# A change to a kernel

A Trainium2 kernel in raw Bass. Each change is traced through the code before it is run; then its result is given, and at the end why.

## The inputs

From the reference program:

~~~python
kernel_name = 'mk_pixart_seq_d1_seqx_r4_915f68'
~~~

The reference program's inputs, by name, type and shape:

~~~text
x: float32 [4, 512, 256]
cond_1024: float32 [4, 256]
ctx_768: float32 [4, 512, 192]
L0_xcond_ln1_w: float32 [256]
L0_xcond_ln1_b: float32 [256]
L0_xcond_g1_w: float32 [256, 256]
L0_xcond_g1_b: float32 [256]
L0_xcond_b1_w: float32 [256, 256]
L0_xcond_b1_b: float32 [256]
L0_xcond_ln2_w: float32 [256]
L0_xcond_ln2_b: float32 [256]
L0_xcond_g2_w: float32 [256, 256]
L0_xcond_g2_b: float32 [256]
L0_xcond_b2_w: float32 [256, 256]
L0_xcond_b2_b: float32 [256]
L0_xcond_sa_wq: float32 [256, 1024]
L0_xcond_sa_wkv: float32 [256, 2048]
L0_xcond_sa_wo: float32 [1024, 256]
L0_xcond_sa_bo: float32 [256]
L0_xcond_ca_lnc_w: float32 [192]
L0_xcond_ca_lnc_b: float32 [192]
L0_xcond_ca_wq: float32 [256, 1024]
L0_xcond_ca_wkv: float32 [192, 2048]
L0_xcond_ca_wo: float32 [1024, 256]
L0_xcond_ca_bo: float32 [256]
L0_xcond_ff_w1: float32 [256, 1024]
L0_xcond_ff_b1: float32 [1024]
L0_xcond_ff_w2: float32 [1024, 256]
L0_xcond_ff_b2: float32 [256]
~~~

## The kernel

This version passes the check below. Parts that the changes do not touch are left out, as marked.

~~~python
import concourse.bass as bass
from concourse import mybir
from contextlib import ExitStack
F32 = mybir.dt.float32
F32R = mybir.dt.float32r
ALU = mybir.AluOpType
ACT = mybir.ActivationFunctionType
AX = mybir.AxisListType
NB = 4
N = 512
TT = N // 128
D = 256
KT = D // 128
DC = 192
CK = DC // KT
DH = 64
H = 16
NP = H // 2
FF = 4 * D
FT = FF // 128
EPS = 1e-5
QKV = 3 * 128
WQKV = KT * QKV
WPACK = WQKV + D
PAIRS = 2 * NP * NB
QUADS = PAIRS // 2
FIRST = -4
JOBS = 2 * QUADS
SCALE = DH ** -0.5
LOADS = (5, 7)
def build(nc, x_d, ctx_d, pack_d, cond_d, ada_d, cols_d, ctxln_d, rows_d, w1_d, w2_d, rope_d, out_d):
    stack = ExitStack()
    with stack:
        attention_only = ExitStack()
        def sb(name, shape, dt=F32, where=stack):
            return where.enter_context(nc.sbuf_tensor(name, shape, dt))
        def sem(name):
            return stack.enter_context(nc.semaphore(name))
# ... lines 39 to 57 left out
        def asb(name, shape, dt=F32):
            return sb(name, shape, dt, attention_only)
# ... lines 60 to 84 left out
        w1_lo = sb("w1_lo", [128, KT, FF], F32R)
        w2_hi = sb("w2_hi", [128, FT, D], F32R)
        w2_lo = sb("w2_lo", [128, FT, D], F32R)
        w1_raw = sb("w1_raw", [128, KT, FF])
        w2_raw = sb("w2_raw", [128, FT, D])
        hid = sb("hid", [128, 4, N])
        hid_hi = sb("hid_hi", [128, 4, N], F32R)
        hid_lo = sb("hid_lo", [128, 4, N], F32R)
        ada_w = probs[:, 0:2, :, :].rearrange("p m k d -> p (m k d)")\
            .rearrange("p (m k d) -> p m k d", m=4, k=KT)
        rope_rows = acc[:, 0, 0, 0:2 * TT * 32].rearrange("p (s t f) -> p s t f", s=2, t=TT)
        y = z.rearrange("p t d -> p (t d)").rearrange("p (r n) -> p r n", r=2)
        raw_qk = lo.bitcast(F32)
        ps = stack.enter_context(nc.psum_tensor("ps", [128, 8, N], F32))
        def sum_ps(g):
            return ps[:, 6 if g == PAIRS - 1 else 0, :]
        av_ps = ps[:, 1, :]
        job_ps = (ps[:, 3, :], ps[:, 4, :])
        side_ps = (ps[:, 5, :], ps[:, 6, :])
        last_ps = (ps[:, 7, :], ps[:, 6, :])
        def ln_ps(n, r):
            return ps[:, (6 if n >= LAST - 1 else 2, 7)[r], :]
        def score_ps(i):
            return ps[:, 2 * (i % 2):2 * (i % 2) + 2, :]
        def peak_ps(i):
            return ps[:, 4 + 2 * (i % 2):6 + 2 * (i % 2), :]
        ada_in = sem("ada_in")
        ada2_in = sem("ada2_in")
# ... lines 113 to 136 left out
        rotated = sem("rotated")
# ... lines 138 to 144 left out
        v_kept = sem("v_kept")
# ... lines 146 to 160 left out
        ffw_loaded = sem("ffw_loaded")
        ffw2_loaded = sem("ffw2_loaded")
        ffw_high = sem("ffw_high")
        ffw_split = sem("ffw_split")
# ... lines 165 to 171 left out
        X, C = 0, 1
# ... lines 173 to 175 left out
        order += [(X, b, 1) for b in range(NB)]
        LAST = len(order) - 1
        def norm_of(kind, sublayer, b):
            return NB + b if kind == C else (b, 2 * NB + b, 3 * NB + b)[sublayer]
        norm_at = {n: (2 * n - 5, 2 * n - 5, 2 * n - 5, True) for n in range(1, NB)}
        for b in range(NB):
            norm_at[norm_of(C, 0, b)] = (5 + 4 * b, 6 + 4 * b, 7 + 4 * b, False)
            p = QUADS - 5 + 2 * b
            norm_at[norm_of(X, 1, b)] = (p, p, p, True)
        norm_at[norm_of(X, 2, 0)] = (PAIRS - 5, PAIRS - 4, PAIRS - 3, False)
        norm_at[norm_of(X, 2, 1)] = (PAIRS - 3, PAIRS - 2, PAIRS - 1, False)
        norm_at[norm_of(X, 2, 2)] = (PAIRS - 1, None, None, False)
        stats_in = {at[0]: n for n, at in norm_at.items()}
        rows_in_period = {at[1]: n for n, at in norm_at.items()}
        turned_in = {at[2]: n for n, at in norm_at.items()}
        low_in = {at[2] + 1: n for n, at in norm_at.items() if at[2]}
        bias_in = {at[0] + 3: n for n, at in norm_at.items() if at[1] is not None and order[n][0] == X}
        STATS = 2 * TT + 1
        STEPS = 6
        ADA_STEPS = 4 * KT
        split_in = {8 * w + dp: (w + 1, m) for w in range(NP - 1) for m, dp in enumerate((3, 4, 6, 9))}
        def source(n):
            kind, b, _ = order[n]
            return (x[:, b, :, :], 128) if kind == X else (ctx_in[:, :, :], CK)
        def quad(u):
            w, b = divmod(u, NB)
            return w, b, w // (NP // 2)
        def is_pair(g):
            return 0 <= g < PAIRS
        def is_quad(u):
            return 0 <= u < QUADS
        def is_job(j):
            return 0 <= j < JOBS
        def loads_until(w):
            return 16 * sum(LOADS[i // (NP // 2)] for i in range(w + 1))
        def refine_rstd(eng, n):
            eng.wait_ge(ln_guess, 2 * n + 2)
            eng.tensor_tensor(newton[:, :], rstd[:, :], rstd[:, :], ALU.mult).then_inc(ln_newton, 1)
            eng.wait_ge(ln_newton, STEPS * n + 1)
            eng.tensor_tensor(newton[:, :], newton[:, :], var_eps[:, :], ALU.mult).then_inc(ln_newton, 1)
            eng.wait_ge(ln_newton, STEPS * n + 2)
            eng.tensor_scalar(newton[:, :], newton[:, :], -0.5, 1.5, ALU.mult, ALU.add).then_inc(ln_newton, 1)
            eng.wait_ge(ln_newton, STEPS * n + 3)
            eng.tensor_tensor(rstd[:, :], newton[:, :], rstd[:, :], ALU.mult).then_inc(ln_newton, 1)
            eng.wait_ge(ln_newton, STEPS * n + 4)
            eng.tensor_tensor(newton[:, :], mean_var[:, :, 0], rstd[:, :], ALU.mult).then_inc(ln_newton, 1)
            eng.wait_ge(ln_newton, STEPS * n + 5)
            eng.tensor_scalar(centre[:, :], newton[:, :], -1.0, None, ALU.mult).then_inc(ln_newton, 1)
        def norm_split(eng, n, r):
            kind, b, _ = order[n]
            rows = source(n)[1]
            high, low = (xn_hi, xn_lo) if kind == X else (ctx_hi, ctx_lo)
            eng.wait_ge(ln_scaled, 2 * n + r + 1)
            eng.tensor_tensor(low[0:rows, b, r, :], y[0:rows, r, :], high[0:rows, b, r, :], ALU.subtract)\
               .then_inc(ln_split, 1)
        def low_weights(eng, w, m):
            eng.wait_ge(w_high, 4 * w + m + 1)
            if m < 2:
                for kt in range(KT):
                    c = slice(kt * D, (kt + 1) * D)
                    split = eng.tensor_tensor(w_lo[:, m, c].rearrange("p (e a f) -> p e a f", e=2, a=4),
                                              w_raw[:, m, c].rearrange("p (a e f) -> p e a f", e=2, a=4),
                                              w_hi[:, m, c].rearrange("p (e a f) -> p e a f", e=2, a=4),
                                              ALU.subtract)
                split.then_inc(w_split, 1)
            else:
                eng.tensor_tensor(w_lo[:, m, :], w_raw[:, m, :], w_hi[:, m, :], ALU.subtract)\
                   .then_inc(w_split, 1)
        block = stack.enter_context(nc.Block())
        @block.sync
        def _(sp):
# ... lines 247 to 266 left out
            def load_ctx(b):
                sp.dma_start(ctx_in[:, :, :], ctx_d[b].rearrange("(t p) d -> p t d", p=128)).then_inc(ctx_loaded, 16)
            def land(j):
                u, k = divmod(j, 2)
                sp.wait_ge(rotated, 2 * j + 1)
                for a in range(2):
                    g = 2 * u + a
                    if g >= 4:
                        sp.wait_ge(scored, 4 * (g - 4) + 4)
                    for e in range(2):
                        if a == 0 and e == 1:
                            sp.wait_ge(rotated, 2 * j + 2)
                        for h in range(2):
                            rows = DH * h + 32 * e
# ... lines 281 to 283 left out
            def land_max(g):
                sp.wait_ge(maxed, 4 * g + 4)
                if g == 0:
                    sp.wait_ge(const_ready, 6)
                else:
                    sp.wait_ge(scored, 4 * (g - 1) + 4)
                for h in range(2):
                    sp.dma_start(max_rows[DH * h:DH * h + 1, :].bitcast(F32), neg_max[:, g % 2, h, :])\
                      .then_inc(max_landed, 16)
            sp.dma_start(x[:, 0, :, :], x_d[0].rearrange("(t p) d -> p t d", p=128)).then_inc(x_in[0], 16)
            load_weights(0)
            for b in range(1, NB):
                sp.dma_start(x[:, b, :, :], x_d[b].rearrange("(t p) d -> p t d", p=128)).then_inc(x_in[b], 16)
            load_ctx(0)
            for p in range(FIRST, PAIRS):
                if is_pair(p + 1):
                    land_max(p + 1)
                if is_job(p + 4):
                    land(p + 4)
                if p % 8 == 1 and p // 8 < NP - 1:
                    w = p // 8
                    sp.wait_ge(w_split, 4 * w + 4)
                    load_weights(w + 1)
                n = rows_in_period.get(p)
                if n is not None and order[n][0] == C and order[n][1] + 1 < NB:
                    sp.wait_ge(ln_rows, TT * (n + 1))
                    load_ctx(order[n][1] + 1)
                if p == PAIRS - 6:
                    sp.wait_ge(w_split, 4 * NP)
                    sp.dma_start(w1_raw[:, :, :], w1_d).then_inc(ffw_loaded, 16)
            sp.wait_ge(rotated, 2 * JOBS)
            sp.dma_start(w2_raw[:, :, :], w2_d).then_inc(ffw2_loaded, 16)
            for b in range(NB):
                sp.wait_ge(y_added, b + 1)
                sp.dma_start(out_d[b].rearrange("(t p) d -> p t d", p=128), x[:, b, :, :]).then_inc(stored, 16)
            sp.wait_ge(stored, 16 * NB)
        @block.gpsimd
        def _(pool):
            pool.memset(ident[:, :], 0.0).then_inc(const_ready, 1)
            pool.memset(zero[:, :], 0.0).then_inc(const_ready, 1)
            pool.memset(pick[:, :].bitcast(F32), 1.0).then_inc(const_ready, 1)
# ... lines 325 to 342 left out
            def rotate(j):
                pool.wait_ge(roped, 2 * j + 2)
                if j > 0:
                    pool.wait_ge(landed, 128 * j)
                else:
                    pool.wait_ge(rope_turned, 1)
                pool.tensor_tensor(eo[:, 0, :], tmp[:, 0, 0, :], tmp[:, 1, 1, :], ALU.subtract).then_inc(rotated, 1)
                pool.tensor_tensor(eo[:, 1, :], tmp[:, 0, 1, :], tmp[:, 1, 0, :], ALU.add).then_inc(rotated, 1)
            def add_bias(n):
                b = order[n][1]
                sublayer = sum(1 for kind, _, _ in order[:n] if kind == X) // NB
                pool.wait_ge(ln_rows, TT * (n + 1))
                pool.tensor_tensor(x[:, b, :, :], x[:, b, :, :],
                                   bias_rows[:, sublayer, :].unsqueeze(1).broadcast_to([128, TT, D]),
                                   ALU.add).then_inc(biased, 1)
            def period(p):
                if p in low_in:
                    norm_split(pool, low_in[p], 0)
                    norm_split(pool, low_in[p], 1)
                if is_pair(p):
                    add_probs(p, 1)
                    add_probs(p, 2)
                n = stats_in.get(p)
                if n is not None and norm_at[n][3]:
                    refine_rstd(pool, n)
                if is_pair(p):
                    add_probs(p, 3)
                if n is not None and not norm_at[n][3]:
                    refine_rstd(pool, n)
                if p in split_in:
                    low_weights(pool, *split_in[p])
                if p in bias_in:
                    add_bias(bias_in[p])
                if is_job(p + 4):
                    rotate(p + 4)
            pool.wait_ge(rows_in, 16)
            add_bias(0)
            for p in range(FIRST, PAIRS):
                period(p)
            for n in (LAST - 2, LAST - 1, LAST):
                norm_split(pool, n, 0)
                norm_split(pool, n, 1)
                add_bias(n)
        @block.scalar
        def _(act):
            act.preload_act_table_set("natural_log_exp_and_others")
            act.dma_start(cond[:, :, :], cond_d).then_inc(ada_in, 16)
            act.dma_start(ada_w[:, 0:2, :, :], ada_d[:, 0:2]).then_inc(ada_in, 16)
            act.dma_start(cols[:, :], cols_d).then_inc(cols_in, 16)
# ... lines 392 to 396 left out
            def guess_rstd(n):
                act.wait_ge(ln_step, STATS * (n + 1))
                act.activation(rstd[:, :], var_eps[:, :], ACT.Ln).then_inc(ln_guess, 1)
                act.wait_ge(ln_guess, 2 * n + 1)
                act.activation(rstd[:, :], rstd[:, :], ACT.Exp, scale=-0.5).then_inc(ln_guess, 1)
            def norm_rows(n):
                src, rows = source(n)
                act.wait_ge(ln_newton, STEPS * (n + 1))
                if n > 0:
                    act.wait_ge(ln_split, 2 * n)
                for tt in range(TT):
                    act.activation(z[:, tt, 0:KT * rows], src[:, tt, :], ACT.Identity, bias=centre[:, tt:tt + 1],
                                   scale=rstd[:, tt:tt + 1]).then_inc(ln_rows, 1)
            def norm(n, r):
                kind, b, ada = order[n]
                rows = source(n)[1]
                act.wait_ge(ln_turned, 2 * n + 2)
                if kind == X:
                    scale, shift = ada_scale[:, ada, r, b:b + 1], ada_shift[:, ada, r, b:b + 1]
                else:
                    scale, shift = ctx_ln[:, 0, r:r + 1], ctx_ln[:, 1, r:r + 1]
                high = (xn_hi if kind == X else ctx_hi)[0:rows, b, r, :]
                turned_rows = ln_ps(n, r)[0:rows, :]
                act.activation(y[0:rows, r, :], turned_rows, ACT.Identity, bias=shift, scale=scale)
                act.activation(high, turned_rows, ACT.Identity, bias=shift, scale=scale).then_inc(ln_scaled, 1)
            def split_weights(w, m):
                act.wait_ge(w_loaded, loads_until(w))
                if w > 0:
                    last = NB * w - 1
                    if m == 0:
                        act.wait_ge(projected, 4 * last + 2)
                    elif m == 1:
                        act.wait_ge(projected, 4 * last + 4)
                    elif m == 2:
                        act.wait_ge(v_projected, 2 * last + 2)
                    else:
                        act.wait_ge(o_projected, 2 * last + 2)
                if m < 2:
                    for kt in range(KT):
                        c = slice(kt * D, (kt + 1) * D)
                        copied = act.copy(w_hi[:, m, c].rearrange("p (e a f) -> p e a f", e=2, a=4),
                                          w_raw[:, m, c].rearrange("p (a e f) -> p e a f", e=2, a=4))
                    copied.then_inc(w_high, 1)
                else:
                    act.copy(w_hi[:, m, :], w_raw[:, m, :]).then_inc(w_high, 1)
            def exp(g, i):
                act.wait_ge(scored, 4 * g + i + 1)
                if g > 0:
                    act.wait_ge(averaged, 4 * (g - 1) + i + 1)
                    act.wait_ge(added, 3 * (g - 1) + max(i, 1))
                act.activation(probs[:, i, :, :], score_ps(i), ACT.Exp, scale=SCALE).then_inc(exped, 1)
            def guess_inverse(g):
                act.wait_ge(summed, g + 1)
                if g > 0:
                    act.wait_ge(inverted, g)
                act.activation(inv[:, :], sum_ps(g), ACT.Ln).then_inc(logged, 1)
                act.wait_ge(logged, g + 1)
                act.activation(inv[:, :], inv[:, :], ACT.Exp, scale=-1.0).then_inc(guessed, 1)
            def high_qk(g):
                act.wait_ge(landed, 128 * (2 * (g // 2) + 2))
                if g >= 2:
                    act.wait_ge(scored, 4 * (g - 2) + 4)
                act.copy(hi[:, g % 2, :, :], raw_qk[:, g % 4, :, :]).then_inc(qk_high, 1)
            def keep_av(g):
                act.wait_ge(averaged, 4 * g + 4)
                if g > 0:
                    act.wait_ge(o_ready, g)
                act.copy(av[:, :], av_ps).then_inc(av_kept, 1)
            def high_o(g):
                act.wait_ge(o_ready, g + 1)
                if g >= 2:
                    act.wait_ge(o_projected, 2 * (g // 2))
                act.copy(o_hi[:, g % 2, :], sum_ps(g)).then_inc(o_high, 1)
            def keep_v(u, r):
                act.wait_ge(v_projected, 2 * u + r + 1)
                if u >= 2:
                    act.wait_ge(averaged, 4 * (2 * u - 3) + 4)
                act.copy(v[:, u % 2, 2 * r:2 * r + 2, :],
                         side_ps[r].rearrange("p (t d) -> p t d", t=2)).then_inc(v_kept, 1)
            def split_ffw(m, c):
                cut = slice(c * N, (c + 1) * N)
                if m == 0:
                    act.wait_ge(v_projected, 2 * QUADS)
                    act.wait_ge(ffw_loaded, 16)
                    high, raw = w1_hi.rearrange("p k f -> p (k f)"), w1_raw.rearrange("p k f -> p (k f)")
                else:
                    act.wait_ge(ffw2_loaded, 16)
                    high, raw = w2_hi.rearrange("p k f -> p (k f)"), w2_raw.rearrange("p k f -> p (k f)")
                act.copy(high[:, cut], raw[:, cut]).then_inc(ffw_high, 1)
            def period(p):
                u = p // 2
                if is_pair(p):
                    for i in range(TT):
                        exp(p, i)
                if is_pair(p - 1):
                    guess_inverse(p - 1)
                if is_pair(p + 2):
                    high_qk(p + 2)
                if p in split_in:
                    split_weights(*split_in[p])
                n = stats_in.get(p)
                at_once = n is not None and norm_at[n][3]
                if at_once:
                    guess_rstd(n)
                    norm_rows(n)
                if is_pair(p - 1):
                    high_o(p - 1)
                if is_pair(p):
                    keep_av(p)
                if n is not None and not at_once:
                    guess_rstd(n)
                turned = turned_in.get(p)
                turned_late = turned is not None and norm_at[turned][3]
                if turned is not None and not turned_late:
                    norm(turned, 0)
                    norm(turned, 1)
                if p % 2 == 1 and is_quad(u + 1):
                    keep_v(u + 1, 0)
                if turned_late:
                    norm(turned, 0)
                if p % 2 == 1 and is_quad(u + 1):
                    keep_v(u + 1, 1)
                if turned_late:
                    norm(turned, 1)
                n = rows_in_period.get(p)
                if n is not None and not norm_at[n][3]:
                    norm_rows(n)
                if p in (PAIRS - 2, PAIRS - 1):
                    for c in range(4):
                        split_ffw(p - PAIRS + 2, c)
            split_weights(0, 0)
            act.wait_ge(rope_in, 32)
            for s in range(2):
                act.copy(eo[:, s, :].rearrange("p (t h f) -> p t h f", t=TT, h=4),
                         rope_rows[:, s, :, :].unsqueeze(2).broadcast_to([128, TT, 4, 32])).then_inc(rope_wide, 1)
            act.wait_ge(rope_turned, 1)
            act.copy(rope[:, :, :], ps[:, 5:7, :]).then_inc(rope_kept, 1)
            split_weights(0, 1)
            guess_rstd(0)
            norm_rows(0)
            act.wait_ge(cols_in, 32)
            act.wait_ge(ada_step, ADA_STEPS)
            norm(0, 0)
            norm(0, 1)
            split_weights(0, 2)
            split_weights(0, 3)
            act.wait_ge(ada_step, 2 * ADA_STEPS)
            for p in range(FIRST, PAIRS):
                period(p)
            def gelu(b, f):
                act.wait_ge(hid_mm, 8 * b + f + 1)
                if f >= 4:
                    act.wait_ge(hid_split, 8 * b + f - 3)
                act.activation(hid[:, f % 4, :], ps[:, (f + 3) % 4, :], ACT.Gelu,
                               bias=cols[:, 8 * KT + f:8 * KT + f + 1]).then_inc(hid_ready, 1)
            norm_rows(LAST - 1)
            gelu(0, 0)
            gelu(0, 1)
            gelu(0, 2)
            act.preload_act_table_set("natural_log_exp_and_others")
            guess_inverse(PAIRS - 1)
            gelu(0, 3)
            high_o(PAIRS - 1)
            gelu(0, 4)
            gelu(0, 5)
            norm(LAST - 1, 0)
            norm(LAST - 1, 1)
            gelu(0, 6)
            gelu(0, 7)
            act.preload_act_table_set("natural_log_exp_and_others")
            guess_rstd(LAST)
            gelu(1, 0)
            norm_rows(LAST)
            for f in range(1, 5):
                gelu(1, f)
            norm(LAST, 0)
            norm(LAST, 1)
            for f in range(5, FT):
                gelu(1, f)
            for b in range(2, NB):
                for f in range(FT):
                    gelu(b, f)
        @block.tensor
        def _(pe):
            def modulate(a):
                pe.wait_ge(*((ada_in, 32), (ada2_in, 16))[a])
                for m in (2 * a, 2 * a + 1):
                    for kt in range(KT):
                        for kc in range(KT):
                            mm = pe.matmul(side_ps[a][:, (m * KT + kt) * NB:(m * KT + kt + 1) * NB],
                                           ada_w[:, m, kc, kt * 128:(kt + 1) * 128], cond[:, kc, :],
                                           start=(kc == 0), stop=(kc == KT - 1))
                mm.then_inc(ada_mm, 1)
            def turn_rope():
                pe.wait_ge(const_ready, 6)
                pe.wait_ge(rope_wide, 2)
                for s in range(2):
                    for tt in range(TT):
                        mm = pe.transpose(ps[:, 5 + s, tt * 128:(tt + 1) * 128],
                                          eo[:, s, tt * 128:(tt + 1) * 128], ident[:, :])
                mm.then_inc(rope_turned, 1)
            def parts(out, a_hi, a_lo, b_hi, b_lo, first=True, last=True):
                pe.matmul(out, a_hi, b_hi, start=first, stop=False)
                pe.matmul(out, a_hi, b_lo, start=False, stop=False)
                return pe.matmul(out, a_lo, b_hi, start=False, stop=last)
            def norm(n, r):
                rows = source(n)[1]
                if r == 0:
                    pe.wait_ge(ln_rows, TT * (n + 1))
                out = ln_ps(n, r)
                for tt in range(TT):
                    mm = pe.transpose(out[0:rows, tt * 128:(tt + 1) * 128],
                                      z[:, tt, r * rows:(r + 1) * rows], ident[:, :])
                mm.then_inc(ln_turned, 1)
            def project(j):
                u, k = divmod(j, 2)
                w, b, phase = quad(u)
                pe.wait_ge(w_split, 4 * w + k + 1)
                pe.wait_ge(ln_split, 2 * norm_of(X, phase, b) + 2)
                if k == 1 and phase == 1:
                    pe.wait_ge(ln_split, 2 * norm_of(C, 0, b) + 2)
                    rows, a_hi, a_lo = CK, ctx_hi, ctx_lo
                else:
                    rows, a_hi, a_lo = 128, xn_hi, xn_lo
                for e in range(2):
                    if 0 < j < 4:
                        pe.wait_ge(roped, 2 * (j - 1) + e + 1)
                    for kt in range(KT):
                        c = slice(kt * 256 + e * 128, kt * 256 + (e + 1) * 128)
                        mm = parts(job_ps[e], w_hi[0:rows, k, c], w_lo[0:rows, k, c],
                                   a_hi[0:rows, b, kt, :], a_lo[0:rows, b, kt, :], kt == 0, kt == KT - 1)
                    mm.then_inc(projected, 1)
            def project_v(u, r):
                w, b, phase = quad(u)
                if r == 0:
                    pe.wait_ge(w_split, 4 * w + 3)
                    if u == 0:
                        pe.wait_ge(ada_step, 2 * ADA_STEPS)
                rows, a_hi, a_lo = (CK, ctx_hi, ctx_lo) if phase == 1 else (128, xn_hi, xn_lo)
                for t in range(2):
                    cut = slice((2 * r + t) * 128, (2 * r + t + 1) * 128)
                    for kt in range(KT):
                        c = slice(kt * 256, (kt + 1) * 256)
                        mm = parts(side_ps[r][:, t * D:(t + 1) * D], a_hi[0:rows, b, kt, cut], a_lo[0:rows, b, kt, cut],
                                   w_hi[0:rows, 2, c], w_lo[0:rows, 2, c], kt == 0, kt == KT - 1)
                mm.then_inc(v_projected, 1)
            def project_out(u, r):
                w = quad(u)[0]
                if r == 0:
                    pe.wait_ge(o_low, 2 * u + 2)
                    pe.wait_ge(w_split, 4 * w + 4)
                out = last_ps[r] if u == QUADS - 1 else side_ps[r]
                for t in range(2):
                    cut = slice((2 * r + t) * 128, (2 * r + t + 1) * 128)
                    for a in range(2):
                        c = slice(a * D, (a + 1) * D)
                        mm = parts(out[:, t * D:(t + 1) * D], o_hi[:, a, cut], o_lo[:, a, cut],
                                   w_hi[:, 3, c], w_lo[:, 3, c], a == 0, a == 1)
                mm.then_inc(o_projected, 1)
            def side_free(p, r):
                u = p // 2
                if p % 2 == 0 and is_quad(u - 1):
                    pe.wait_ge(o_added, 2 * (u - 1) + r + 1)
                if p % 2 == 1 and is_quad(u + 1):
                    pe.wait_ge(v_kept, 2 * (u + 1) + r + 1)
            def score(g, kt):
                if kt == 0:
                    pe.wait_ge(qk_low, g + 1)
                    pe.wait_ge(max_landed, 32 * (g + 1))
                    if g > 0:
                        pe.wait_ge(av_kept, g)
                    if g > 1:
                        pe.wait_ge(o_low, g - 1)
                if kt == 1 and g - 1 in turned_in:
                    pe.wait_ge(ln_scaled, 2 * turned_in[g - 1] + 1)
                if kt >= 2:
                    pe.wait_ge(exped, 4 * g + kt - 1)
                cut = slice(kt * 128, (kt + 1) * 128)
                out = score_ps(kt)
                half = (slice(0, DH), slice(DH, 128))
                q_hi, k_hi = hi[:, g % 2, 0, :], hi[:, g % 2, 1, :]
                q_lo, k_lo = lo[:, g % 4, 0, :], lo[:, g % 4, 1, :]
                for h in range(2):
                    pe.matmul(out[:, h, :], pick[half[h], :], max_rows[half[h], :], start=True, stop=False)
                for h in range(2):
                    pe.matmul(out[:, h, :], k_hi[half[h], cut], q_hi[half[h], :], start=False, stop=False)
                for h in range(2):
                    pe.matmul(out[:, h, :], k_hi[half[h], cut], q_lo[half[h], :], start=False, stop=False)
                for h in range(2):
                    mm = pe.matmul(out[:, h, :], k_lo[half[h], cut], q_hi[half[h], :], start=False, stop=True)
                mm.then_inc(scored, 1)
            def peak(g, i):
                p = g - 1
# ... lines 690 to 701 left out
                for h in range(2):
                    half = slice(DH * h, DH * h + DH)
                    mm = pe.matmul(out[:, h, :], hi[half, g % 2, 0, cut], hi[half, g % 2, 1, :], start=True, stop=True)
                mm.then_inc(peaked, 1)
            def total(g):
                pe.wait_ge(added, 3 * g + 3)
                if is_pair(g + 1):
                    pe.wait_ge(exped, 4 * (g + 1) + 3)
                else:
                    pe.wait_ge(o_added, 2 * (QUADS - 1))
                for h in range(2):
                    mm = pe.matmul(sum_ps(g)[DH * h:DH * h + DH, :], ones[:, :], acc[:, g % 2, h, :], start=True, stop=True)
                mm.then_inc(summed, 1)
            def average(g, kt):
                u, a = divmod(g, 2)
                if kt == 0:
                    pe.wait_ge(v_kept, 2 * u + 2)
                    pe.wait_ge(exped, 4 * g + 3)
                elif kt == 3:
                    pe.wait_ge(exped, 4 * g + 4)
                for h in range(2):
                    c = a * 128 + h * DH
                    mm = pe.matmul(av_ps[DH * h:DH * h + DH, :], v[:, u % 2, kt, c:c + DH], probs[:, kt, h, :],
                                   start=(kt == 0), stop=(kt == TT - 1))
                mm.then_inc(averaged, 1)
            def period(p):
                u = p // 2
                for i in range(TT):
                    if is_pair(p):
                        score(p, i)
                    if is_pair(p + 1):
                        peak(p + 1, i)
                if is_pair(p - 1):
                    total(p - 1)
                if is_pair(p):
                    for kt in range(TT):
                        average(p, kt)
                if is_pair(p + 1):
                    pe.wait_ge(maxed, 4 * (p + 1) + 4)
                n = turned_in.get(p)
                at_once = n is not None and norm_at[n][3]
                if n is not None and not at_once:
                    norm(n, 0)
                    norm(n, 1)
                if is_job(p + 4):
                    project(p + 4)
                if p % 2 == 0 and is_quad(u - 1):
                    project_out(u - 1, 0)
                    project_out(u - 1, 1)
                if p % 2 == 1 and is_quad(u + 1):
                    project_v(u + 1, 0)
                if at_once:
                    norm(n, 0)
                    norm(n, 1)
                if p % 2 == 1 and is_quad(u + 1):
                    project_v(u + 1, 1)
            turn_rope()
            norm(0, 0)
            norm(0, 1)
            pe.wait_ge(rope_kept, 1)
            modulate(0)
            modulate(1)
            for p in range(FIRST, PAIRS):
                period(p)
            def mlp(b):
                pe.wait_ge(ln_split, 2 * (norm_of(X, 2, 0) + b) + 2)
                def hidden(f):
                    if f >= 4:
                        pe.wait_ge(hid_ready, 8 * b + f - 3)
                    if b == 0 and f == 1:
                        pe.wait_ge(o_low, PAIRS - 1)
                    if b == 0 and f == 2:
                        pe.wait_ge(av_kept, PAIRS)
                    if b == 0 and f == 3:
                        pe.wait_ge(ln_scaled, 2 * (LAST - 1))
                    cut = slice(f * 128, (f + 1) * 128)
                    for kt in range(KT):
                        mm = parts(ps[:, (f + 3) % 4, :], w1_hi[:, kt, cut], w1_lo[:, kt, cut],
                                   xn_hi[:, b, kt, :], xn_lo[:, b, kt, :], kt == 0, kt == KT - 1)
                    mm.then_inc(hid_mm, 1)
                def down(f):
                    if f == 0 and b > 0:
                        pe.wait_ge(y_added, b)
                    pe.wait_ge(hid_split, 8 * b + f + 1)
                    for tt in range(TT):
                        out = ps[:, 4 + tt // 2, tt % 2 * D:(tt % 2 + 1) * D]
                        cut = slice(tt * 128, (tt + 1) * 128)
                        high, low = hid_hi[:, f % 4, cut], hid_lo[:, f % 4, cut]
                        for n, (a, c) in enumerate(((high, w2_hi), (high, w2_lo), (low, w2_hi))):
                            mm = pe.matmul(out, a, c[:, f, :], start=(f == 0 and n == 0 and tt % 2 == 0),
                                           stop=(f == FT - 1 and n == 2), skip_group_check=True)
                    mm.then_inc(y_step, 1)
                def blocks(first, last):
                    for f in range(first, last):
                        if f + 3 < FT:
                            hidden(f + 3)
                        down(f)
                for f in range(3):
                    hidden(f)
                if b == 0:
                    total(PAIRS - 1)
                    pe.wait_ge(ffw_split, 8)
                    blocks(0, 3)
                    project_out(QUADS - 1, 0)
                    project_out(QUADS - 1, 1)
                    blocks(3, 5)
                    pe.wait_ge(o_added, 2 * QUADS)
                    norm(LAST - 1, 0)
                    norm(LAST - 1, 1)
                    blocks(5, FT)
                elif b == 1:
                    blocks(0, 4)
                    pe.wait_ge(ln_scaled, 2 * LAST)
                    norm(LAST, 0)
                    norm(LAST, 1)
                    blocks(4, FT)
                else:
                    blocks(0, FT)
            pe.wait_ge(ffw_split, 4)
            pe.wait_ge(o_added, 2 * (QUADS - 1))
            for b in range(NB):
                mlp(b)
        @block.vector
        def _(dve):
            def gamma(a, kt, beta=0):
                at = ((2 * a + beta) * KT + kt) * NB
                return side_ps[a][:, at:at + NB]
            def col(j, kt):
                return cols[:, j * KT + kt:j * KT + kt + 1]
            def modulate(a):
                dve.wait_ge(ada_mm, a + 1)
# ... lines 833 to 848 left out
            def norm_stats(n):
                kind, b, _ = order[n]
                src = source(n)[0]
                if kind == C:
                    dve.wait_ge(ctx_loaded, 16 * (b + 1))
                elif n < NB:
                    dve.wait_ge(x_in[b], 16)
                else:
                    sublayer = (n - NB) // NB
                    dve.wait_ge(o_added, 2 * (NB * (NP // 2 * sublayer - 1) + b) + 2)
                for tt in range(TT):
                    dve.bn_stats(stats[:, tt, :], src[:, tt, :]).then_inc(ln_step, 1)
                dve.wait_ge(ln_step, STATS * n + TT)
                if n > 0:
                    dve.wait_ge(ln_rows, TT * n)
                for tt in range(TT):
                    dve.bn_aggr(mean_var[:, tt, :], stats[:, tt, :]).then_inc(ln_step, 1)
                dve.wait_ge(ln_step, STATS * n + 2 * TT)
                dve.tensor_scalar(var_eps[:, :], mean_var[:, :, 1], EPS, None, ALU.add).then_inc(ln_step, 1)
            def peak(g, i):
                dve.wait_ge(peaked, 4 * g + i + 1)
                if i == 0 and g > 1:
                    dve.wait_ge(max_landed, 32 * (g - 1))
                dve.tensor_reduce(neg_max[:, g % 2, :, i], peak_ps(i), AX.X, ALU.max, negate=True).then_inc(maxed, 1)
            def normalise(g):
                dve.wait_ge(guessed, g + 1)
                o_ps = sum_ps(g)
                dve.scalar_tensor_tensor(o_ps, o_ps, -1.0, inv[:, :], ALU.mult, ALU.mult).then_inc(corrected, 1)
                dve.wait_ge(corrected, g + 1)
                dve.scalar_tensor_tensor(o_ps, o_ps, 2.0, inv[:, :], ALU.add, ALU.mult).then_inc(inverted, 1)
                dve.wait_ge(inverted, g + 1)
                dve.wait_ge(av_kept, g + 1)
                dve.tensor_tensor(o_ps, o_ps, av[:, :], ALU.mult).then_inc(o_ready, 1)
            def low_o(g):
                dve.wait_ge(o_high, g + 1)
                dve.tensor_tensor(o_lo[:, g % 2, :], sum_ps(g), o_hi[:, g % 2, :], ALU.subtract).then_inc(o_low, 1)
            def low_qk(g):
                dve.wait_ge(qk_high, g + 1)
                dve.tensor_tensor(lo[:, g % 4, :, :], raw_qk[:, g % 4, :, :], hi[:, g % 2, :, :], ALU.subtract)\
                   .then_inc(qk_low, 1)
            def rotate(j, e):
                dve.wait_ge(projected, 2 * j + e + 1)
                if j == 0:
                    dve.wait_ge(rope_kept, 1)
                elif e == 0:
                    dve.wait_ge(rotated, 2 * j)
                dve.tensor_tensor(tmp[:, e, :, :], job_ps[e].unsqueeze(1).broadcast_to([128, 2, N]), rope[:, :, :],
                                  ALU.mult).then_inc(roped, 1)
            def add_out(u, r):
                _, b, phase = quad(u)
                if r == 0:
                    dve.wait_ge(biased, NB * phase + b + 1)
                dve.wait_ge(o_projected, 2 * u + r + 1)
                rows = x[:, b, 2 * r:2 * r + 2, :]
                out = last_ps[r] if u == QUADS - 1 else side_ps[r]
                dve.tensor_tensor(rows, out.rearrange("p (t d) -> p t d", d=D), rows, ALU.add)\
                   .then_inc(o_added, 1)
            def split_ffw(m, c):
                cut = slice(c * N, (c + 1) * N)
                dve.wait_ge(ffw_high, 4 * m + c + 1)
                high, low, raw = ((w1_hi, w1_lo, w1_raw), (w2_hi, w2_lo, w2_raw))[m]
                flat = [t.rearrange("p k f -> p (k f)") for t in (high, low, raw)]
                dve.tensor_tensor(flat[1][:, cut], flat[2][:, cut], flat[0][:, cut], ALU.subtract)\
                   .then_inc(ffw_split, 1)
            def period(p):
                u = p // 2
                if is_pair(p + 1):
                    for i in range(TT):
                        peak(p + 1, i)
                n = stats_in.get(p)
                if n is not None:
                    norm_stats(n)
                if is_pair(p - 1):
                    normalise(p - 1)
                    low_o(p - 1)
                if n is None and is_pair(p + 2):
                    low_qk(p + 2)
                if is_job(p + 4):
                    rotate(p + 4, 0)
                    rotate(p + 4, 1)
                if n is not None and is_pair(p + 2):
                    low_qk(p + 2)
                if p % 2 == 0 and is_quad(u - 1):
                    add_out(u - 1, 0)
                    add_out(u - 1, 1)
                if p in (PAIRS - 2, PAIRS - 1):
                    for c in range(4):
                        split_ffw(p - PAIRS + 2, c)
            norm_stats(0)
            refine_rstd(dve, 0)
            low_weights(dve, 0, 0)
            low_weights(dve, 0, 1)
            modulate(0)
            norm_split(dve, 0, 0)
            norm_split(dve, 0, 1)
            modulate(1)
            low_weights(dve, 0, 2)
            low_weights(dve, 0, 3)
            for p in range(FIRST, PAIRS):
                period(p)
            def split_hid(b, f):
                dve.wait_ge(hid_ready, 8 * b + f + 1)
                if f >= 4:
                    dve.wait_ge(y_step, 8 * b + f - 3)
                dve.tensor_copy(hid_hi[:, f % 4, :], hid[:, f % 4, :]).then_inc(hid_rounded, 1)
                dve.wait_ge(hid_rounded, 8 * b + f + 1)
                dve.tensor_tensor(hid_lo[:, f % 4, :], hid[:, f % 4, :], hid_hi[:, f % 4, :], ALU.subtract)\
                   .then_inc(hid_split, 1)
            def add_y(b):
                dve.wait_ge(biased, 2 * NB + b + 1)
                dve.wait_ge(y_step, 8 * b + 8)
                rows = x[:, b, :, :].rearrange("p t d -> p (t d)")
                dve.tensor_tensor(rows, ps[:, 4:6, :].rearrange("p a n -> p (a n)"), rows, ALU.add)\
                   .then_inc(y_added, 1)
            for f in range(3):
                split_hid(0, f)
            normalise(PAIRS - 1)
            split_hid(0, 3)
            low_o(PAIRS - 1)
            split_hid(0, 4)
            add_out(QUADS - 1, 0)
            add_out(QUADS - 1, 1)
            split_hid(0, 5)
            norm_stats(LAST)
            split_hid(0, 6)
            split_hid(0, 7)
            add_y(0)
            refine_rstd(dve, LAST)
            for b in range(1, NB):
                for f in range(FT):
                    split_hid(b, f)
                add_y(b)
def rotation_table():
    import numpy as np
    inv = np.float32(1.0) / np.float32(10000.0) ** (np.arange(0, DH, 2, dtype=np.float32) / np.float32(DH))
    angle = np.arange(N, dtype=np.float32)[:, None] * inv[None, :]
    cos, sin = np.cos(angle), np.sin(angle)
    both = np.stack([np.concatenate([cos, cos], 1), np.concatenate([-sin, sin], 1)])
    both = both.reshape(2, TT, 128, 1, DH).transpose(2, 0, 1, 3, 4)
    factor = np.array([DH ** -0.5] * 2 + [1.0] * 2, np.float32).reshape(1, 1, 1, 4, 1)
    return np.ascontiguousarray(both * factor, np.float32)
def kernel(**inputs):
    import numpy as np
    import concourse.bacc as bacc
    from concourse.bass_utils import run_bass_kernel_spmd
    def get(name):
        return np.asarray(inputs[name if name in inputs else "L0_xcond_" + name])
    def by_rows(a, tiles):
        return a.reshape(tiles, -1, a.shape[-1]).transpose(1, 0, 2)
    def pairs(a, apart):
        a = a.reshape(-1, NP, 2, DH // 2, 2) if apart else a.reshape(-1, NP, 2, 2, DH // 2)
        if apart:
            a = a.transpose(0, 1, 2, 4, 3)
        return a.reshape(-1, NP, 128).transpose(1, 0, 2)
# ... lines 1003 to 1034 left out
    args = [nc.dram_tensor(n, a.shape, mybir.dt.from_np(a.dtype), kind="ExternalInput").ap()
            for n, a in arrays.items()]
    out = nc.dram_tensor("out", (NB, N, D), F32, kind="ExternalOutput").ap()
# ... lines 1038 to 1040 left out
~~~

## The check

Each version is built for the chip and then run in the instruction-level simulator with its race detector on. The run must end, and the outputs must be finite and agree with the reference within bounds. A version can fail by a data race, a semaphore race, a deadlock, NaN or inf, wrong values, a read of memory that it has not written, or a refusal by the build. The simulator fills memory that was never written with NaN and refuses most reads of bytes that still belong to an earlier tile.

## Change 1, to the kernel above

~~~diff
--- before.py
+++ after.py
@@ -96,6 +96,8 @@
         y = z.rearrange("p t d -> p (t d)").rearrange("p (r n) -> p r n", r=2)
         raw_qk = lo.bitcast(F32)
         ps = stack.enter_context(nc.psum_tensor("ps", [128, 8, N], F32))
+        def v_ps(u, r):
+            return ps[:, (3 if u == QUADS - 1 else 5) + r, :]
         def sum_ps(g):
             return ps[:, 6 if g == PAIRS - 1 else 0, :]
         av_ps = ps[:, 1, :]
@@ -182,14 +184,18 @@
             norm_at[norm_of(C, 0, b)] = (5 + 4 * b, 6 + 4 * b, 7 + 4 * b, False)
             p = QUADS - 5 + 2 * b
             norm_at[norm_of(X, 1, b)] = (p, p, p, True)
-        norm_at[norm_of(X, 2, 0)] = (PAIRS - 5, PAIRS - 4, PAIRS - 3, False)
-        norm_at[norm_of(X, 2, 1)] = (PAIRS - 3, PAIRS - 2, PAIRS - 1, False)
+        norm_at[norm_of(X, 2, 0)] = (PAIRS - 5, PAIRS - 5, PAIRS - 4, True)
+        norm_at[norm_of(X, 2, 1)] = (PAIRS - 3, PAIRS - 3, PAIRS - 2, True)
         norm_at[norm_of(X, 2, 2)] = (PAIRS - 1, None, None, False)
         stats_in = {at[0]: n for n, at in norm_at.items()}
         rows_in_period = {at[1]: n for n, at in norm_at.items()}
         turned_in = {at[2]: n for n, at in norm_at.items()}
         low_in = {at[2] + 1: n for n, at in norm_at.items() if at[2]}
         bias_in = {at[0] + 3: n for n, at in norm_at.items() if at[1] is not None and order[n][0] == X}
+        bias_in.pop(PAIRS - 2)
+        bias_in[PAIRS - 1] = norm_of(X, 2, 0)
+        v_in = {2 * u - 1: u for u in range(1, QUADS - 1)}
+        v_in[PAIRS - 4] = QUADS - 1
         STATS = 2 * TT + 1
         STEPS = 6
         ADA_STEPS = 4 * KT
@@ -311,8 +317,9 @@
                 if p == PAIRS - 6:
                     sp.wait_ge(w_split, 4 * NP)
                     sp.dma_start(w1_raw[:, :, :], w1_d).then_inc(ffw_loaded, 16)
-            sp.wait_ge(rotated, 2 * JOBS)
-            sp.dma_start(w2_raw[:, :, :], w2_d).then_inc(ffw2_loaded, 16)
+                if p == PAIRS - 4:
+                    sp.wait_ge(rotated, 2 * JOBS)
+                    sp.dma_start(w2_raw[:, :, :], w2_d).then_inc(ffw2_loaded, 16)
             for b in range(NB):
                 sp.wait_ge(y_added, b + 1)
                 sp.dma_start(out_d[b].rearrange("(t p) d -> p t d", p=128), x[:, b, :, :]).then_inc(stored, 16)
@@ -379,7 +386,8 @@
             add_bias(0)
             for p in range(FIRST, PAIRS):
                 period(p)
-            for n in (LAST - 2, LAST - 1, LAST):
+            add_bias(LAST - 2)
+            for n in (LAST - 1, LAST):
                 norm_split(pool, n, 0)
                 norm_split(pool, n, 1)
                 add_bias(n)
@@ -472,7 +480,7 @@
                 if u >= 2:
                     act.wait_ge(averaged, 4 * (2 * u - 3) + 4)
                 act.copy(v[:, u % 2, 2 * r:2 * r + 2, :],
-                         side_ps[r].rearrange("p (t d) -> p t d", t=2)).then_inc(v_kept, 1)
+                         v_ps(u, r).rearrange("p (t d) -> p t d", t=2)).then_inc(v_kept, 1)
             def split_ffw(m, c):
                 cut = slice(c * N, (c + 1) * N)
                 if m == 0:
@@ -506,24 +514,24 @@
                 if n is not None and not at_once:
                     guess_rstd(n)
                 turned = turned_in.get(p)
-                turned_late = turned is not None and norm_at[turned][3]
+                turned_late = turned is not None and norm_at[turned][0] == p
                 if turned is not None and not turned_late:
                     norm(turned, 0)
                     norm(turned, 1)
-                if p % 2 == 1 and is_quad(u + 1):
-                    keep_v(u + 1, 0)
+                if p in v_in:
+                    keep_v(v_in[p], 0)
                 if turned_late:
                     norm(turned, 0)
-                if p % 2 == 1 and is_quad(u + 1):
-                    keep_v(u + 1, 1)
+                if p in v_in:
+                    keep_v(v_in[p], 1)
                 if turned_late:
                     norm(turned, 1)
                 n = rows_in_period.get(p)
                 if n is not None and not norm_at[n][3]:
                     norm_rows(n)
-                if p in (PAIRS - 2, PAIRS - 1):
+                if p in (PAIRS - 3, PAIRS - 2):
                     for c in range(4):
-                        split_ffw(p - PAIRS + 2, c)
+                        split_ffw(p - PAIRS + 3, c)
             split_weights(0, 0)
             act.wait_ge(rope_in, 32)
             for s in range(2):
@@ -549,30 +557,26 @@
                     act.wait_ge(hid_split, 8 * b + f - 3)
                 act.activation(hid[:, f % 4, :], ps[:, (f + 3) % 4, :], ACT.Gelu,
                                bias=cols[:, 8 * KT + f:8 * KT + f + 1]).then_inc(hid_ready, 1)
-            norm_rows(LAST - 1)
+            guess_inverse(PAIRS - 1)
             gelu(0, 0)
+            high_o(PAIRS - 1)
             gelu(0, 1)
             gelu(0, 2)
-            act.preload_act_table_set("natural_log_exp_and_others")
-            guess_inverse(PAIRS - 1)
-            gelu(0, 3)
-            high_o(PAIRS - 1)
-            gelu(0, 4)
-            gelu(0, 5)
+            norm_rows(LAST - 1)
+            for f in range(3, 7):
+                gelu(0, f)
             norm(LAST - 1, 0)
             norm(LAST - 1, 1)
-            gelu(0, 6)
             gelu(0, 7)
             act.preload_act_table_set("natural_log_exp_and_others")
             guess_rstd(LAST)
             gelu(1, 0)
             norm_rows(LAST)
-            for f in range(1, 5):
+            for f in range(1, 7):
                 gelu(1, f)
             norm(LAST, 0)
             norm(LAST, 1)
-            for f in range(5, FT):
-                gelu(1, f)
+            gelu(1, 7)
             for b in range(2, NB):
                 for f in range(FT):
                     gelu(b, f)
@@ -637,7 +641,7 @@
                     cut = slice((2 * r + t) * 128, (2 * r + t + 1) * 128)
                     for kt in range(KT):
                         c = slice(kt * 256, (kt + 1) * 256)
-                        mm = parts(side_ps[r][:, t * D:(t + 1) * D], a_hi[0:rows, b, kt, cut], a_lo[0:rows, b, kt, cut],
+                        mm = parts(v_ps(u, r)[:, t * D:(t + 1) * D], a_hi[0:rows, b, kt, cut], a_lo[0:rows, b, kt, cut],
                                    w_hi[0:rows, 2, c], w_lo[0:rows, 2, c], kt == 0, kt == KT - 1)
                 mm.then_inc(v_projected, 1)
             def project_out(u, r):
@@ -657,8 +661,8 @@
                 u = p // 2
                 if p % 2 == 0 and is_quad(u - 1):
                     pe.wait_ge(o_added, 2 * (u - 1) + r + 1)
-                if p % 2 == 1 and is_quad(u + 1):
-                    pe.wait_ge(v_kept, 2 * (u + 1) + r + 1)
+                if p in v_in:
+                    pe.wait_ge(v_kept, 2 * v_in[p] + r + 1)
             def score(g, kt):
                 if kt == 0:
                     pe.wait_ge(qk_low, g + 1)
@@ -739,22 +743,22 @@
                 if is_pair(p + 1):
                     pe.wait_ge(maxed, 4 * (p + 1) + 4)
                 n = turned_in.get(p)
-                at_once = n is not None and norm_at[n][3]
+                at_once = n is not None and norm_at[n][0] == p
                 if n is not None and not at_once:
                     norm(n, 0)
                     norm(n, 1)
                 if is_job(p + 4):
                     project(p + 4)
+                if p in v_in:
+                    project_v(v_in[p], 0)
+                if at_once:
+                    norm(n, 0)
+                    norm(n, 1)
+                if p in v_in:
+                    project_v(v_in[p], 1)
                 if p % 2 == 0 and is_quad(u - 1):
                     project_out(u - 1, 0)
                     project_out(u - 1, 1)
-                if p % 2 == 1 and is_quad(u + 1):
-                    project_v(u + 1, 0)
-                if at_once:
-                    norm(n, 0)
-                    norm(n, 1)
-                if p % 2 == 1 and is_quad(u + 1):
-                    project_v(u + 1, 1)
             turn_rope()
             norm(0, 0)
             norm(0, 1)
@@ -796,19 +800,21 @@
                         if f + 3 < FT:
                             hidden(f + 3)
                         down(f)
-                for f in range(3):
-                    hidden(f)
+                hidden(0)
                 if b == 0:
                     total(PAIRS - 1)
+                hidden(1)
+                hidden(2)
+                if b == 0:
                     pe.wait_ge(ffw_split, 8)
-                    blocks(0, 3)
+                    blocks(0, 1)
                     project_out(QUADS - 1, 0)
                     project_out(QUADS - 1, 1)
-                    blocks(3, 5)
+                    blocks(1, 4)
                     pe.wait_ge(o_added, 2 * QUADS)
                     norm(LAST - 1, 0)
                     norm(LAST - 1, 1)
-                    blocks(5, FT)
+                    blocks(4, FT)
                 elif b == 1:
                     blocks(0, 4)
                     pe.wait_ge(ln_scaled, 2 * LAST)
@@ -931,9 +937,9 @@
                 if p % 2 == 0 and is_quad(u - 1):
                     add_out(u - 1, 0)
                     add_out(u - 1, 1)
-                if p in (PAIRS - 2, PAIRS - 1):
+                if p in (PAIRS - 3, PAIRS - 2):
                     for c in range(4):
-                        split_ffw(p - PAIRS + 2, c)
+                        split_ffw(p - PAIRS + 3, c)
             norm_stats(0)
             refine_rstd(dve, 0)
             low_weights(dve, 0, 0)
@@ -960,18 +966,17 @@
                 rows = x[:, b, :, :].rearrange("p t d -> p (t d)")
                 dve.tensor_tensor(rows, ps[:, 4:6, :].rearrange("p a n -> p (a n)"), rows, ALU.add)\
                    .then_inc(y_added, 1)
-            for f in range(3):
-                split_hid(0, f)
             normalise(PAIRS - 1)
-            split_hid(0, 3)
+            split_hid(0, 0)
             low_o(PAIRS - 1)
-            split_hid(0, 4)
+            split_hid(0, 1)
+            split_hid(0, 2)
             add_out(QUADS - 1, 0)
             add_out(QUADS - 1, 1)
-            split_hid(0, 5)
+            split_hid(0, 3)
             norm_stats(LAST)
-            split_hid(0, 6)
-            split_hid(0, 7)
+            for f in range(4, FT):
+                split_hid(0, f)
             add_y(0)
             refine_rstd(dve, LAST)
             for b in range(1, NB):
~~~

### Trace

1. The diff, hunk by hunk.
 - `v_ps(u, r)` is new: PSUM banks 3 and 4 for quad 31, banks 5 and 6 for every other quad.
 - `norm_at` for norms 12 and 13 moves; `bias_in` is edited; a new dict `v_in` maps period to quad.
 - The `w2_raw` load on the sync queue moves into period 60.
 - The Pool tail loses `norm_split` for norm 13 and keeps `add_bias(LAST - 2)`.
 - `keep_v` reads `v_ps`.
 - The ACT period takes `keep_v` from `v_in`, redefines `turned_late`, and moves `split_ffw` to periods 61 and 62.
 - The ACT tail is reordered (`guess_inverse`, `high_o`, `norm_rows`, `norm`).
 - `project_v` writes `v_ps`; `side_free` waits by `v_in`.
 - The PE period takes `project_v` from `v_in`, now before `project_out`; `at_once` is redefined.
 - The `mlp` block order changes: `total`, `project_out`, `norm`.
 - DVE `split_ffw` moves by one period, and the DVE tail is reordered.

2. Constants. `PAIRS = 64`, `QUADS = 32`, `JOBS = 64`, `FIRST = -4`. The norms are X0: 0..3, C: 4..7, X1: 8..11, X2: 12..15, so `LAST = 15`, on the reading that the hidden `order` lines hold four of each group, as `norm_of` states.

3. `norm_at` and `bias_in`. Norm 12 is now (59, 59, 60, True) and norm 13 is (61, 61, 62, True). Is `bias_in.pop(PAIRS - 2)` a KeyError? Norm 12 gives key 59 + 3 = 62, which is `PAIRS - 2`, so the pop succeeds and key 63 receives norm 12. Norm 13 gives key 64, which no period reaches, and the tail's `add_bias(LAST - 2)` covers it. `stats_in` keys stay 59, 61 and 63. Stats 12 wait `o_added` for quad 28, which `add_out` serves in period 58, so the input is ready.

4. `v_in` trips. `v_in = {2 * u - 1: u for u in range(1, QUADS - 1)}`. First trip: u = 1, key 1. Middle: u = 15, key 29. Last: u = 30, key 59. Then `v_in[PAIRS - 4] = QUADS - 1` gives key 60, quad 31. The old condition was `p % 2 == 1 and is_quad(u + 1)` with `u = p // 2`. For p = 1 it gives quad 1; for p = 59 quad 30; for p = 61 quad 31. For p = -1, Python gives `-1 // 2 = -1` and `-1 % 2 = 1`, so u + 1 = 0 and `is_quad(0)` is true: the old code served quad 0 in period -1, which the loop from `FIRST = -4` visits. For p = -3 the quad is -1, not served. Key -1 is absent from `v_in`.

5. Is quad 0 served anywhere else? The PE prelude is `turn_rope()`, `norm(0, 0)`, `norm(0, 1)`, the wait on `rope_kept`, `modulate(0)`, `modulate(1)`; no `project_v`. The ACT prelude has `split_weights`, the rope copies, `guess_rstd(0)`, `norm_rows(0)`, `norm(0, *)`; no `keep_v`. The tails run after period 63 and hold neither. The `if u == 0:` branch inside `project_v` is now never taken. So `project_v(0, *)` and `keep_v(0, *)` are gone.

6. Who waits for them? `average(0, 0)`, in PE period 0, has `pe.wait_ge(v_kept, 2 * u + 2)` with u = 0, that is `v_kept >= 2`. `v_kept` rises only by `keep_v`, on ACT. ACT's first `keep_v` is now `keep_v(1, 0)` in period 1. Can ACT reach period 1? In period 0 it runs four `exp`, `high_qk(2)`, and then `keep_av(0)`, whose first line is `act.wait_ge(averaged, 4 * g + 4)`, that is `averaged >= 4`. `averaged` rises only in `average`, which PE has not begun. So PE waits on ACT and ACT waits on PE.

7. Could the count be met by other means even past that? `keep_v(1, 0)` waits `v_projected >= 2 * 1 + 0 + 1 = 3`, while `project_v(1, *)` takes the count only from 0 to 2. The counts are therefore off by two throughout, and quad 1 would also stall. The later `act.wait_ge(v_projected, 2 * QUADS)` asks 64, while 31 quads give 62. Three independent waits are short, and the first is the one in step 6.

8. Does any data fault come before period 0? Removing `keep_v(0)` also removes ACT reads of banks 5 and 6 in period -1, and the `side_free` wait on them falls away; no access is left there to guard. `project_v(0)` also carried `pe.wait_ge(ada_step, 2 * ADA_STEPS)`, which held later PE writes behind the DVE `modulate` reads of banks 5 and 6. Does a peak score write those banks too early? ACT itself waits `ada_step` for `2 * ADA_STEPS` before its periods, and `high_qk` follows, so the `hi` data that peaks use comes after those reads; the waits inside `peak` and parts of the DVE `modulate` are left out. `project(0)` writes banks 3 and 4, which those reads do not touch. No race shows in the printed lines.

9. Remaining places, briefly. Banks 3 and 4 for quad 31: `project(63)` runs in period 59, and DVE `rotate` reads those banks before `roped`. Does `project_v(31)` in period 60 wait for those reads? It carries only the `w_split` wait itself, and intermediate waits run through `peak`, partly left out; this lies far beyond the stall. The `w2_raw` load waits `rotated >= 128`, and job 63 rotates in period 59, so it could be met. The new tail order in `mlp` is likewise never reached.

10. Weighing. The missing quad 0 is certain on every schedule: PE is held at `average(0, 0)` with `v_kept` at 0, and ACT is held at `keep_av(0)` with `averaged` at 0. The possible ordering question on banks 3 and 4 comes some sixty periods later. The forecast is a hang in period 0.

Verdict before the run: it deadlocks (chance of passing: 2 in 100).

### Result

The version deadlocked.

~~~text
DeadlockException: Deadlock detected!
simulate(): machine quiescent with 6 timeline(s) still parked — deadlock:
  Core 0: PE waits for ACT, ACT waits for PE.
  Core 0: PE is stuck at I-5069 (EventSemaphore, just before kernel.py:728): v_kept (Sem137) is 0 and must be >= 2. ACT I-2444 (TensorCopy, kernel.py:482) would add 1, but comes 23 instructions after I-2404, where ACT is stuck; 61 more instructions would add to it.
  Core 0: ACT is stuck at I-2404 (TensorCopy, kernel.py:472): averaged (Sem141) is 0 and must be >= 4. PE I-5071 (Matmult, kernel.py:728) would add 1, but comes 2 instructions after I-5069, where PE is stuck; 255 more instructions would add to it.
  Core 0: SP is stuck at I-111 (EventSemaphore, just before kernel.py:288): rotated (Sem129) is 8 and must be >= 9. PL I-1222 (TensorTensor, kernel.py:356) would add 1, but comes 1 instruction after I-1221, where PL is stuck; 119 more instructions would add to it.
  Core 0: DVE is stuck at I-12722 (EventSemaphore, just before kernel.py:901): projected (Sem127) is 8 and must be >= 9. PE I-5087 (Matmult, kernel.py:605) would add 1, but comes 15 instructions after I-5069, where PE is stuck; 119 more instructions would add to it.
  Core 0: PL is stuck at I-1221 (EventSemaphore, just before kernel.py:356): roped (Sem128) is 8 and must be >= 10. DVE I-12723 (TensorTensor, kernel.py:901) would add 1, but comes 1 instruction after I-12722, where DVE is stuck; 119 more instructions would add to it.
~~~

## Trying a fix

Steps 4 to 7 found it: `v_in` lacks key -1, so `v_kept` is 0 against 2 and `averaged` 0 against 4. Quad 0 must return. Likely too, `side_free(60, 0)` covers only half of quad 31, whose second half now lies in bank 4, not 6; `score(61, 0)` should wait for both.

~~~diff
--- before.py
+++ after.py
@@ -195,5 +195,5 @@
         bias_in.pop(PAIRS - 2)
         bias_in[PAIRS - 1] = norm_of(X, 2, 0)
-        v_in = {2 * u - 1: u for u in range(1, QUADS - 1)}
+        v_in = {2 * u - 1: u for u in range(QUADS - 1)}
         v_in[PAIRS - 4] = QUADS - 1
         STATS = 2 * TT + 1
@@ -668,4 +668,6 @@
                     pe.wait_ge(qk_low, g + 1)
                     pe.wait_ge(max_landed, 32 * (g + 1))
+                    if g == PAIRS - 3:
+                        pe.wait_ge(v_kept, 2 * QUADS)
                     if g > 0:
                         pe.wait_ge(av_kept, g)
~~~

Period -1 serves quad 0 again, so both counts reach 64 and period 0 runs on. The wait before `score(61, 0)` keeps scores and peaks off banks 3 and 4 until both `keep_v(31, r)` copies end; ACT issues them in period 60 and they need nothing of period 61, so no new cycle arises. The risk is a second fault in the earlier `split_ffw` and `w2_raw` accesses, whose memory placement is partly left out. Chance of passing: 84 in 100.

The patched version passed the check.

The run confirms that quad 0 is served again and that the added wait closes no cycle; the patched version was not run on a chip. The added wait was not tested alone, and its need rests on left-out lines of `peak`. It holds `score(61, 0)`, which writes banks 0 and 1 only, earlier than banks 3 and 4 require. `side_free` looks like the closer place to mend, but its calls are not in the printed lines.

## Why change 1 failed

The deciding rule comes from the code: a wait whose increments all lie behind a wait for something that the waiter does only after its own wait cannot end. Before the change the test `p % 2 == 1 and is_quad(u + 1)` protected these lines, since it also held in period -1 and so issued quad 0 before `average(0, 0)`.

The second line of the patch rests on another rule: the write of a bank has to be ordered after the copy that reads it, for instance by a wait that counts this copy or by a chain of waits that leads back to it. With banks 5 and 6, r named the bank for every quad. With banks 3 and 4, the order on `keep_v(31, 1)` has to be in place before a peak score writes bank 4. No run showed that fault by itself.

A chip would be harmed by the missing quad too, since the same semaphore waits run there; the Trainium skill's page on debugging hangs names unsatisfiable waits as a usual cause.

The trace in hindsight. The trace's forecast was right. Steps 4 to 6 decided it: the hand run at p = -1, the search for any other issue of quad 0, and the two waits facing each other. Step 7's count of 31 quads, two increments each, holds too.

Step 2 leaned on left-out `order` lines, and step 8 on the partly left-out `peak` and `modulate`. Step 9's doubt about `rotate` and `project_v(31)` can be settled from printed lines: in period 60 PE waits `maxed` for 4 × 61 + 4 before `project_v`, and DVE issues those peaks after `rotate(63, e)` of period 59.

What the trace did not ask is who guards bank 4 after `keep_v(31, 1)`, where `side_free` still counts by r. The patched version adds that order, and its run reported nothing on banks 3 and 4; the pass does not show whether the wait was needed.

To carry over. When a condition on a period number is replaced by a table, list the trips of the old condition from the loop's first value, negative periods with floor division included, and check that each one has its key. When a buffer moves to other banks, check again each wait that was counted by the old bank.
